# A change to a kernel

A Trainium2 kernel in raw Bass. Each change is traced through the code before it is run; then its result is given, and at the end why.

## The inputs

The reference program's inputs, by name, type and shape:

~~~text
L0_attn_x: float32 [8, 512, 128]
L0_attn_alpha: float32 []
L0_attn_Wq: float32 [128, 128]
L0_attn_bq: float32 [128]
L0_attn_Wk: float32 [128, 128]
L0_attn_bk: float32 [128]
L0_attn_Wv: float32 [128, 128]
L0_attn_bv: float32 [128]
L0_attn_W_o: float32 [16, 8, 8]
L0_attn_Wfc: float32 [128, 128]
L0_attn_bfc: float32 [128]
L0_ffn_router_w: float32 [8, 128]
L0_ffn_expert_bias: float32 [8]
L0_ffn_w1: float32 [8, 256, 128]
L0_ffn_w3: float32 [8, 256, 128]
L0_ffn_w2: float32 [8, 128, 256]
L0_ffn_sw1: float32 [2, 256, 128]
L0_ffn_sw3: float32 [2, 256, 128]
L0_ffn_sw2: float32 [2, 128, 256]
L1_attn_Wq: float32 [128, 128]
L1_attn_Wk: float32 [128, 128]
L1_attn_Wv: float32 [128, 128]
L1_attn_Wo: float32 [128, 128]
L1_ffn_w_g: float32 [8, 128]
L1_ffn_c_fc: float32 [8, 128, 512]
L1_ffn_c_proj: float32 [8, 512, 128]
~~~

## The kernel

This version passes the check below. Parts that the changes do not touch are left out, as marked.

~~~python
from contextlib import ExitStack
import concourse.bass as bass
from concourse import mybir
ALU = mybir.AluOpType
ACT = mybir.ActivationFunctionType
AX = mybir.AxisListType
F32 = mybir.dt.float32
F32R = mybir.dt.float32r
BF16 = mybir.dt.bfloat16
I32 = mybir.dt.int32
P = 128
B, S, D = 8, 512, 128
TOK = B * S
TPC = S // P
TILES = TOK // P
H, HD = 16, 8
E = 8
NSH = 2
HID0, HID1 = 256, 512
HB0, HB1 = HID0 // P, HID1 // P
U0, U1 = NSH + E, E
CAP = int(1.25 * TOK * 2 / E)
EPS = 1e-5
NEG = -1e30
WIN = 2 * P
HALO = 64
INV_SQRT = 1.0 / float(HD) ** 0.5
CLAMP = 2e6
FAR = float(2 ** 21)
def macaron(nc, x, alpha, w_qkv0, bias_rows0, wo0, wo0_t, wfc0, router0, expert_bias, up0, down0,
            w_qkv1, wo1, router1, up1, down1, out, stop_after=99):
    ctx = ExitStack()
    with ctx:
        def sb(name, shape, dt=F32, stack=ctx):
            return stack.enter_context(nc.sbuf_tensor(name, shape, dt))
        def sem(name):
            return ctx.enter_context(nc.semaphore(name))
        ps = ctx.enter_context(nc.psum_tensor("ps", [P, 8, 512], F32))
        X = sb("X", [P, TILES, D])
        XT = sb("XT", [P, TOK])
        up1_hi = sb("up1_hi", [P, U1, HID1], F32R)
        up1_lo = sb("up1_lo", [P, U1, HID1], F32R)
        dn1 = sb("dn1", [P, U1, HB1, D])
        ident = sb("ident", [P, P])
        ident_b = sb("ident_b", [P, P], BF16)
        before = sb("before", [P, P], BF16)
        ones_b = sb("ones_b", [P, P], BF16)
        ones_f = sb("ones_f", [P, P])
        half_neg = sb("half_neg", [P, TPC])
        rw = [sb("rw0", [P, E]), sb("rw1", [P, E])]
        ebias = sb("ebias", [P, 2, E])
# ... lines 52 to 84 left out
        ENGINES = 4
        def barrier(eng, k):
            eng.drain().then_inc(bar, 1)
            eng.wait_ge(bar, ENGINES * (k + 1))
        def tiles_of(c):
            return X[:, bass.ds(TPC * c, TPC), :]
        def norm_stats_vector(eng, s, i, c):
            eng.drain()
            for t in range(TPC):
                eng.bn_stats(bn[:, t, :], X[:, bass.ds(TPC * c + t, 1), :].rearrange("p a d -> p (a d)"))
            eng.drain()
            for t in range(TPC):
                eng.bn_aggr(mv[:, t, :], bn[:, t, :])
            eng.drain()
            eng.tensor_scalar(var_eps[:, :], mv[:, :, 1], EPS, None, ALU.add).then_inc(s["var_ready"], 1)
        def norm_apply_vector(eng, s, i, c):
            eng.wait_ge(s["rstd_ready"], i + 1)
            eng.wait_ge(s["tr_done"], i + 1)
            for t in range(TPC):
                last = eng.tensor_scalar(xn[:, t, :], X[:, bass.ds(TPC * c + t, 1), :].rearrange("p a d -> p (a d)"),
                                         mv[:, t, 0:1], rstd[:, t:t + 1], ALU.subtract, ALU.mult)
            last.then_inc(s["xn_ready"], 1)
        def norm_logits_vector(eng, s, i, c, lay):
            eng.wait_ge(s["lg_done"], i + 1)
            lg = ps[:, 7, 0:TPC * E].rearrange("p (t e) -> p t e", e=E)
            dst = logits[:, bass.ds(TPC * c, TPC), :]
            eng.tensor_tensor(dst, lg, ebias[:, lay, :].unsqueeze(1).to_broadcast([P, TPC, E]),
                              ALU.add).then_inc(s["lg_copied"], 1)
        def norm_gpsimd(eng, s, i):
            eng.wait_ge(s["var_ready"], i + 1)
            eng.tensor_tensor(rstd[:, :], var_eps[:, :], half_neg[:, :], ALU.pow).then_inc(s["rstd_ready"], 1)
        def norm_turn_tensor(eng, s, i, bank=6):
            eng.wait_ge(s["xn_ready"], i + 1)
            eng.wait_ge(s["xt_copied"], 2 * i + 2)
            for t in range(TPC):
                last = eng.transpose(ps[:, bank, t * P:(t + 1) * P], xn[:, t, :], ident[:, :])
            last.then_inc(s["tr_done"], 1)
        def norm_logits_tensor(eng, s, i, lay):
            eng.wait_ge(s["xt_copied"], 2 * i + 4)
            eng.wait_ge(s["lg_copied"], i + 1)
            for t in range(TPC):
                last = eng.matmul(ps[:, 7, t * E:(t + 1) * E], xT_c[:, t * P:(t + 1) * P], rw[lay][:, :],
                                  start=True, stop=True)
            last.then_inc(s["lg_done"], 1)
        def norm_scalar(eng, s, i, c, lay, bank=6):
            eng.wait_ge(s["tr_done"], i + 2)
            if lay is not None:
                eng.wait_ge(s["lg_copied"], i + 1)
            eng.activation(xT_c[:, :], ps[:, bank, :], ACT.Copy).then_inc(s["xt_copied"], 1)
            eng.activation(XT[:, bass.ds(c * S, S)], ps[:, bank, :], ACT.Copy).then_inc(s["xt_copied"], 1)
        def norm_credits_tensor(eng, s):
            eng.sem_inc(s["tr_done"], 1)
        def norm_credits_scalar(eng, s):
            eng.sem_inc(s["xt_copied"], 2)
        def norm_credits_vector(eng, s, lay):
            if lay is not None:
                eng.sem_inc(s["lg_copied"], 1)
        def norm_vector(eng, s, i, c, lay):
            norm_stats_vector(eng, s, i, c)
            norm_apply_vector(eng, s, i, c)
            if lay is not None:
                norm_logits_vector(eng, s, i, c, lay)
        def norm_tensor(eng, s, i, lay):
            norm_turn_tensor(eng, s, i)
            if lay is not None:
                norm_logits_tensor(eng, s, i, lay)
        def last_chunk(c):
            return (c + (B - 1)) % B
        def ffn_shape(lay):
            return (U0, HB0, 2, 2) if lay == 0 else (U1, HB1, 1, 4)
        def split_gpsimd(eng, s, XS, i, c):
            eng.wait_ge(s["xs_free"], i + 1)
            hi = XS[:, bass.ds((i % 2) * 2 * S, S)]
            lo = XS[:, bass.ds((i % 2) * 2 * S + S, S)]
            xt = XT[:, bass.ds(c * S, S)]
            eng.tensor_copy(hi, xt)
            eng.drain()
            eng.tensor_tensor(lo, xt, hi.bitcast(F32), ALU.subtract).then_inc(s["split_done"], 1)
        def ffn_tensor(eng, s, lay, XS, hT, w_hi, w_lo, dn, nxt):
            U, HB, G, RING = ffn_shape(lay)
# ... lines 165 to 203 left out
        def ffn_scalar(eng, s, lay, act_out, nxt):
            U, HB, G, RING = ffn_shape(lay)
# ... lines 206 to 220 left out
        def ffn_vector(eng, s, lay, act_out, hT, acc, nxt):
            U, HB, G, RING = ffn_shape(lay)
# ... lines 223 to 261 left out
        def ffn_gpsimd(eng, s, XS, nxt):
            split_gpsimd(eng, s, XS, 0, 0)
            with eng.Fori(0, B) as c:
                if nxt != "end":
                    norm_gpsimd(eng, s, c)
                split_gpsimd(eng, s, XS, c + 1, (c + 1) % B)
            if nxt != "end":
                norm_gpsimd(eng, s, B)
        def route_vector(eng, buf, n, lay):
            work, oh, oh_b, m, ex, pr, rank, tot, cum, incr = buf
            def be(a):
                return a.unsqueeze(2).to_broadcast([P, TILES, E])
# ... lines 274 to 332 left out
        def route_scalar(eng, buf, n):
            ex = buf[4]
            eng.wait_ge(step, n + 2)
            eng.activation(ex[:, 1, :], ex[:, 0, :], ACT.Exp).then_inc(step, 1)
        def route_tensor(eng, buf, n, lay):
            oh_b = buf[2]
            if lay == 1:
                eng.wait_ge(step, n + 3)
                rhs = oh_b[:, :, :, :].rearrange("p k e t -> p (k e t)")
                eng.matmul(ps[:, 0, :], before[:, :], rhs, start=True, stop=True)
                eng.matmul(ps[:, 1, :], ones_b[:, :], rhs, start=True, stop=True).then_inc(step, 1)
        ROUTE_STEPS = [3, 4]
        def route_buffers(stack, phase):
            def b(name, shape, dt=F32):
                return sb(f"{phase}_{name}", shape, dt, stack)
            return [b("r_work", [P, 3, TILES, E]), b("r_oh", [P, 2, TILES, E]), b("r_ohb", [P, 2, E, TILES], BF16),
                    b("r_m", [P, 3, TILES]), b("r_ex", [P, 3, TILES]), b("r_pr", [P, 2, TILES]),
                    b("r_rank", [P, 2, TILES, E]), b("r_tot", [P, E, 2, TILES]), b("r_cum", [P, E, 2 * TILES]), incr]
# ... lines 351 to 353 left out
        def run(name, body):
            with nc.Block() as block:
                body(block)
        OUT = 7
        def project_tensor(eng, s, c, lay, xa):
            eng.wait_ge(s["xs_ready"], c + 1)
            for t in range(TPC):
                last = eng.matmul(ps[:, t, 0:3 * D], xa[:, t * P:(t + 1) * P], qkv_w[lay][:, :],
                                  start=True, stop=True)
            last.then_inc(s["pj_done"], 1)
        def tail_steps(s, lay, rows_of, on, oT, rden):
            def turn_out_tensor(eng, n, t):
                eng.wait_ge(s["ot_copied"], TPC * n)
                eng.wait_ge(s["on_ready"], TPC * n + t)
                for g in range(4):
                    last = eng.transpose(ps[:, OUT, g * P:(g + 1) * P], rows_of(t, g), ident[:, :])
                last.then_inc(s["on_tr"], 1)
            def divide_vector(eng, n, t):
                eng.wait_ge(s["on_tr"], TPC * n + t + 1)
                v = ps[:, OUT, :].rearrange("p (h r) -> p h r", r=32)
                eng.reciprocal(rden, v[:, :, HD])
                eng.drain()
                eng.tensor_tensor(on[:, t, :].rearrange("p (h d) -> p h d", d=HD), v[:, :, 0:HD],
                                  rden.unsqueeze(2).to_broadcast([P, H, HD]), ALU.mult).then_inc(s["on_ready"], 1)
            def turn_back_tensor(eng, n):
                eng.wait_ge(s["on_ready"], TPC * (n + 1))
                for t in range(TPC):
                    last = eng.transpose(ps[:, OUT, t * P:(t + 1) * P], on[:, t, :], ident[:, :])
                last.then_inc(s["oT_tr"], 1)
            def copy_back_scalar(eng, n):
                eng.wait_ge(s["oT_tr"], n)
                eng.activation(oT[:, :], ps[:, OUT, :], ACT.Copy).then_inc(s["oT_ready"], 1)
            def project_out_tensor(eng, n):
                eng.wait_ge(s["oT_ready"], n)
                for t in range(TPC):
                    last = eng.matmul(ps[:, OUT, t * P:(t + 1) * P], oT[:, t * P:(t + 1) * P], out_w[lay][:, :],
                                      start=True, stop=True)
                last.then_inc(s["o_done"], 1)
            def residual_vector(eng, n, chunk):
                eng.wait_ge(s["o_done"], n)
                x_c = tiles_of(chunk)
                eng.tensor_tensor(x_c, x_c, ps[:, OUT, :].rearrange("p (t d) -> p t d", d=D),
                                  ALU.add).then_inc(s["x_added"], 1)
            return (turn_out_tensor, divide_vector, turn_back_tensor, copy_back_scalar, project_out_tensor,
                    residual_vector)
        r0 = ExitStack()
        bq_s, bk, bv, bfc = (sb(n, [P, D], F32, r0) for n in ("bq_s", "bk", "bv", "bfc"))
# ... lines 401 to 405 left out
        with ExitStack() as st:
# ... lines 407 to 415 left out
            def body(block):
                s = sems["P"]
                @block.sync
                def _(eng):
# ... lines 420 to 423 left out
                    eng.dma_start(ebias[:, 0, :], expert_bias.to_broadcast([P, E])).then_inc(load["small"], 16)
                    eng.dma_start(alpha_s[:, :], alpha.to_broadcast([P, 1])).then_inc(load["small"], 16)
                    for n, dst in enumerate((bq_s, bk, bv, bfc)):
                        eng.dma_start(dst[:, :], bias_rows0[n:n + 1, :].to_broadcast([P, D])).then_inc(load["small"], 16)
                    eng.wait_ge(consts_ready, 1)
                    for h in range(H):
                        eng.dma_start(wo_t[h * HD:(h + 1) * HD, h * HD:(h + 1) * HD], wo0_t[h]).then_inc(load["small"], 16)
                    eng.dma_start(stage[:, :], up0).then_inc(load["up0"], 16)
                    eng.dma_start(dn0[:, :, :, :], down0).then_inc(load["rest"], 16)
# ... lines 433 to 479 left out
                def _(eng):
                    for c in range(B):
                        eng.wait_ge(s["tr_done"], c + 1)
                        eng.activation(XT[:, c * S:(c + 1) * S], ps[:, c % 6, :], ACT.Copy).then_inc(s["xt_copied"], 1)
                    eng.wait_ge(load["up0"], 16)
                    eng.activation(up0_hi[:, :, :].rearrange("p u n -> p (u n)"), stage[:, :],
                                   ACT.Copy).then_inc(s["split_done"], 1)
                    eng.wait_ge(step, 1)
                    eng.activation(out_w[0][:, :], ps[:, 6, 0:D], ACT.Copy)
                    barrier(eng, 0)
                @block.vector
                def _(eng):
                    eng.wait_ge(load["x"], 16)
                    for c in range(B):
# ... lines 494 to 500 left out
                        eng.tensor_scalar(var_0[:, tiles[0]:tiles[0] + TPC], mv_0[:, tiles[0]:tiles[0] + TPC, 1], EPS,
                                          None, ALU.add).then_inc(s["var_ready"], 1)
                    for c in range(B):
                        eng.wait_ge(s["rstd_ready"], c + 1)
# ... lines 505 to 520 left out
        def ffn_phase(name, lay, nxt):
# ... lines 522 to 525 left out
            U, HB, G, RING = ffn_shape(lay)
            load_number = 2 if name == "F1b" else 1
            w_hi, w_lo, dn = (up0_hi, up0_lo, dn0) if lay == 0 else (up1_hi, up1_lo, dn1)
            with ExitStack() as st:
                XS = sb(f"{name}_xs", [P, 2 * 2 * S], F32R, st)
# ... lines 531 to 533 left out
                with ExitStack() as st2:
                    buf = route_buffers(st2, name)
                    route_done = sem(f"{name}_route_done")
                    def body_r(block):
# ... lines 538 to 541 left out
                            def _(eng):
                                eng.wait_ge(bar, ENGINES * b0)
                                eng.dma_start(w_raw[:, :], up1).then_inc(load["up1"], 16)
                                eng.dma_start(dn1[:, :, :, :], down1).then_inc(load["dn1"], 16)
                            @block.gpsimd
                            def _(eng):
                                eng.wait_ge(up1_top, load_number)
                                eng.tensor_tensor(w_rest, w_raw[:, :], w_top.bitcast(F32),
                                                  ALU.subtract).then_inc(up1_split, 1)
                        @block.vector
                        def _(eng):
                            route_vector(eng, buf, n0, lay)
                            eng.drain().then_inc(route_done, 1)
                            eng.wait_ge(route_done, 3)
                        @block.scalar
                        def _(eng):
                            route_scalar(eng, buf, n0)
                            if lay == 1:
                                eng.wait_ge(load["up1"], 16 * load_number)
                                eng.activation(w_top, w_raw[:, :], ACT.Copy).then_inc(up1_top, 1)
                            eng.drain().then_inc(route_done, 1)
                            eng.wait_ge(route_done, 3)
                        @block.tensor
                        def _(eng):
                            route_tensor(eng, buf, n0, lay)
                            if lay == 1:
                                eng.wait_ge(load["dn1"], 16 * load_number)
                                eng.wait_ge(up1_split, load_number)
                            eng.drain().then_inc(route_done, 1)
                            eng.wait_ge(route_done, 3)
# ... lines 572 to 574 left out
                    def _(eng):
                        ffn_tensor(eng, s, lay, XS, hT, w_hi, w_lo, dn, nxt)
                        barrier(eng, b0)
                    @block.scalar
                    def _(eng):
                        ffn_scalar(eng, s, lay, act_out, nxt)
                        barrier(eng, b0)
                    @block.vector
                    def _(eng):
                        ffn_vector(eng, s, lay, act_out, hT, acc, nxt)
                        barrier(eng, b0)
                    @block.gpsimd
                    def _(eng):
                        ffn_gpsimd(eng, s, XS, nxt)
                        barrier(eng, b0)
                run(name, body)
        def window(t):
            lo, hi = max(0, t * P - HALO), min(S, t * P - HALO + WIN)
            return lo, hi, lo - (t * P - HALO), hi - (t * P - HALO)
        def unit_head(u, r, b):
            return 2 * (u // 2) + r, 2 * (u % 2) + b
        def bank_of(t, side):
            return ((0, 1), (4, 5))[t % 2][side]
        def attn0():
            name, lay, nxt = "A0", 0, 0
            UNITS = 4 * TPC
            MR, PR = 3, 4
            VB = TPC + 1
            s = sems[name]
            b0, n0 = state["bar"], state["step"]
            state["bar"] += 1
            state["step"] += 5
            with ExitStack() as st:
                def ab(n, shape, dt=F32):
                    return sb(f"{name}_{n}", shape, dt, st)
                QA = ab("QA", [P, TPC, H, 32], F32R)
                KA = ab("KA", [P, TPC, H, 32], F32R)
                VA = ab("VA", [P, VB, H, 32])
                QT = ab("QT", [P, 4, S], F32R)
                KT = ab("KT", [P, 4, S], F32R)
                M = ab("M", [P, MR, 2, 2, WIN])
                OT = ab("OT", [P, TPC, S])
                nmax = ab("nmax", [P, MR, 2, 2])
                rden = ab("rden", [P, H])
                PT = dn1[:, :, :, :].rearrange("p u b d -> p (u b d)").rearrange("p (n k q) -> p n k q", n=PR, k=2)
                qs = M[:, 0].rearrange("p b r w -> p (b r w)").rearrange("p (a t d) -> p a t d", a=2, t=TPC)
                xa = M[:, 1, 0].rearrange("p r w -> p (r w)")
                (turn_out_tensor, divide_vector, turn_back_tensor, copy_back_scalar, project_out_tensor,
                 residual_vector) = tail_steps(s, lay, lambda t, g: OT[:, t, g * P:(g + 1) * P], xn, xT_c, rden[:, :])
                dist = OT[:, 0:2, :].rearrange("p a q -> p (a q)").rearrange("p (a w) -> p a w", w=WIN)
                dist_i = OT[:, 2, 0:WIN].bitcast(I32)
                mask = ab("mask", [P, WIN])
                pad_ready = sem("A0_pad_ready")
                def older(c):
                    return (c + (B - 2)) % B
                def blocks(t):
                    _, _, w0, w1 = window(t)
                    return (w0, P), (P, w1)
                def copy_turned(eng, c, n, k, done):
                    k0, k1 = blocks(n // 4)[k]
                    eng.wait_ge(s["pt_done"], c * UNITS + n + 1)
                    if n >= PR:
                        eng.wait_ge(s["pv_done"], c * (UNITS // 2) + (n - PR) // 2 + 1)
                    dst, src = PT[0:k1 - k0, n % PR, k, :], ps[0:k1 - k0, 4 + k, :]
                    if k == 0:
                        eng.activation(dst, src, ACT.Copy).then_inc(done, 1)
                    else:
                        eng.tensor_copy(dst, src).then_inc(done, 1)
                def copy_out(eng, c, t):
                    eng.wait_ge(s["pv_done"], c * (UNITS // 2) + 2 * t + 2)
                    eng.activation(OT[:, t, :], ps[:, 6 + t % 2, :], ACT.Copy).then_inc(s["ot_copied"], 1)
                def body(block):
                    @block.gpsimd
# ... lines 648 to 660 left out
                        norm_gpsimd(eng, s, B + 1)
                        barrier(eng, b0)
                    @block.scalar
                    def _(eng):
                        norm_credits_scalar(eng, s)
                        eng.preload_act_table(ACT.Exp)
                        eng.activation(col[:, 17:18], alpha_s[:, :], ACT.Exp, scale=-1.0).then_inc(step, 1)
                        eng.wait_ge(step, n0 + 3)
                        eng.activation(col[:, 22:23], ps[:, 0, 0:1], ACT.Exp, scale=-1.0).then_inc(step, 1)
                        def chunk(c, first):
                            eng.activation(xa[:, :], XT[:, bass.ds(c * S, S)], ACT.Copy).then_inc(s["xs_ready"], 1)
                            for t in range(TPC):
                                eng.wait_ge(s["qk_tr"], 2 * (c * TPC + t) + 1)
                                eng.activation(QT[:, :, t * P:(t + 1) * P],
                                               ps[:, bank_of(t, 0), :].rearrange("p (g q) -> p g q", g=4),
                                               ACT.Copy).then_inc(s["q_copied"], 1)
                            norm_scalar(eng, s, c, older(c), nxt)
                            for n in range(UNITS + 2):
                                if n >= 2:
                                    copy_turned(eng, c, n - 2, 0, s["pa_copied"])
                                if n < UNITS:
                                    _, _, w0, w1 = window(n // 4)
                                    eng.wait_ge(s["m_ready"], c * UNITS + n + 1)
                                    for b in range(2):
                                        for r in range(2):
                                            m = M[:, n % MR, b, r, w0:w1]
                                            last = eng.activation(m, m, ACT.Exp, scale=-1.0,
                                                                  bias=nmax[:, n % MR, b, r:r + 1])
                                    last.then_inc(s["exp_done"], 1)
                                if n == 4 and not first:
                                    copy_back_scalar(eng, c)
                                if n >= 7 and (n - 7) % 4 == 0:
                                    copy_out(eng, c, (n - 7) // 4)
                            copy_out(eng, c, TPC - 1)
                        chunk(0, True)
                        with eng.Fori(1, B) as c:
                            chunk(c, False)
                        copy_back_scalar(eng, B)
                        norm_scalar(eng, s, B, B - 2, nxt)
                        norm_scalar(eng, s, B + 1, B - 1, nxt)
                        barrier(eng, b0)
                    @block.vector
                    def _(eng):
                        norm_credits_vector(eng, s, nxt)
                        eng.sem_inc(s["on_ready"], TPC)
                        def bias_vector(eng, chunk):
                            x_c = tiles_of(chunk)
                            eng.tensor_tensor(x_c, x_c, bfc[:, :].unsqueeze(1).to_broadcast([P, TPC, D]), ALU.add)
# ... lines 709 to 742 left out
                        def chunk(c, first):
                            norm_stats_vector(eng, s, c, older(c))
                            eng.wait_ge(s["pj_done"], c + 1)
                            pj = ps[:, 0:4, :]
                            eng.scalar_tensor_tensor(out=qs[:, 0], in0=pj[:, :, 0:D], scalar=INV_SQRT,
                                                     in1=bq_s[:, :].unsqueeze(1).to_broadcast([P, TPC, D]),
                                                     op0=ALU.mult, op1=ALU.add)
                            eng.tensor_tensor(qs[:, 1], pj[:, :, D:2 * D],
                                              bk[:, :].unsqueeze(1).to_broadcast([P, TPC, D]), ALU.add)
                            for v, m in ((pj[:, 1:TPC, 2 * D:3 * D], VA[:, 1:TPC, :, 0:HD]),
                                         (ps[0:HALO, TPC, 0:2 * D].rearrange("p (t d) -> p t d", d=D),
                                          VA[0:HALO, 0:VB:VB - 1, :, 0:HD])):
                                rows, nb = v.shape[0], v.shape[1]
                                eng.tensor_tensor(m, v.rearrange("p t (h d) -> p t h d", d=HD),
                                                  bv[0:rows, :].rearrange("p (h d) -> p h d", d=HD).unsqueeze(1)
                                                  .to_broadcast([rows, nb, H, HD]), ALU.add)
                            norm_apply_vector(eng, s, c, older(c))
                            eng.drain()
                            q3 = qs[:, 0].rearrange("p t (h d) -> p (t h) d", d=HD)
                            k3 = qs[:, 1].rearrange("p t (h d) -> p (t h) d", d=HD)
                            qa = QA[:, :, :, :].rearrange("p t h r -> p (t h) r")
                            ka = KA[:, :, :, :].rearrange("p t h r -> p (t h) r")
                            eng.tensor_copy(qa[:, :, 0:HD], q3)
                            eng.tensor_copy(qa[:, :, HD:2 * HD], q3)
                            eng.tensor_copy(ka[:, :, 0:HD], k3)
                            eng.tensor_copy(ka[:, :, 2 * HD:3 * HD], k3)
                            eng.drain()
                            eng.tensor_tensor(qa[:, :, 2 * HD:3 * HD], q3, qa[:, :, 0:HD].bitcast(F32), ALU.subtract)
                            eng.tensor_tensor(ka[:, :, HD:2 * HD], k3, ka[:, :, 0:HD].bitcast(F32), ALU.subtract)
                            eng.drain().then_inc(s["asm_done"], 1)
                            for t in range(TPC):
                                eng.wait_ge(s["qk_tr"], 2 * (c * TPC + t) + 2)
                                eng.tensor_copy(KT[:, :, t * P:(t + 1) * P],
                                                ps[:, bank_of(t, 1), :].rearrange("p (g q) -> p g q", g=4))\
                                    .then_inc(s["k_copied"], 1)
                            norm_logits_vector(eng, s, c, older(c), nxt)
                            for n in range(UNITS + 2):
                                if n < UNITS:
                                    _, _, w0, w1 = window(n // 4)
                                    eng.wait_ge(s["sc_done"], c * UNITS + n + 1)
                                    if n >= MR:
                                        eng.wait_ge(s["pt_done"], c * UNITS + n - MR + 1)
                                    eng.sem_inc(s["unit_begun"], 1)
                                    for b in range(2):
                                        for r in range(2):
                                            last = eng.tensor_tensor_reduce(
                                                M[:, n % MR, b, r, w0:w1],
                                                ps[:, 2 * (n % 2) + b, r * WIN + w0:r * WIN + w1], mask[:, w0:w1],
                                                -1.0, 3e38, ALU.add, ALU.min, nmax[:, n % MR, b, r:r + 1])
                                    last.then_inc(s["m_ready"], 1)
                                if n >= 2:
                                    copy_turned(eng, c, n - 2, 1, s["pb_copied"])
                                if not first:
                                    if n < TPC:
                                        divide_vector(eng, c, n)
                                    if n == TPC:
                                        bias_vector(eng, last_chunk(c))
                                    if n == TPC + 2:
                                        residual_vector(eng, c, last_chunk(c))
# ... lines 802 to 813 left out
                    def _(eng):
# ... lines 815 to 820 left out
                        def scores(n):
                            t, u = n // 4, n % 4
                            lo, hi, w0, w1 = window(t)
                            for r in range(2):
                                for b in range(2):
                                    g, j = unit_head(u, r, b)
                                    last = eng.matmul(ps[:, 2 * (n % 2) + b, r * WIN + w0:r * WIN + w1],
                                                      QT[32 * j:32 * j + 24, g, t * P:(t + 1) * P],
                                                      KT[32 * j:32 * j + 24, g, lo:hi], start=True, stop=True)
                            return last
                        def turn(n):
                            whole_first = sorted(enumerate(blocks(n // 4)), key=lambda b: b[1][0] - b[1][1])
                            for k, (k0, k1) in whole_first:
                                for b in range(2):
                                    for r in range(2):
                                        i = 2 * b + r
                                        last = eng.transpose(ps[0:k1 - k0, 4 + k, i * P:(i + 1) * P],
                                                             M[:, n % MR, b, r, k0:k1], ident[:, :])
                            return last
                        def outputs(d):
                            t = d // 2
                            for r in range(2):
                                for k in range(2):
                                    for n in (2 * d, 2 * d + 1):
                                        for b in range(2):
                                            g, j = unit_head(n % 4, r, b)
                                            i = 2 * b + r
                                            last = eng.matmul(ps[32 * j:32 * j + 32, 6 + t % 2, g * P:(g + 1) * P],
                                                              VA[:, t + k, 4 * g + j, :],
                                                              PT[:, n % PR, k, i * P:(i + 1) * P], start=(k == 0),
                                                              stop=(k == 1), skip_group_check=True)
                            return last
                        def weigh(eng, c, d):
                            eng.wait_ge(s["pa_copied"], c * UNITS + 2 * d + 2)
                            eng.wait_ge(s["pb_copied"], c * UNITS + 2 * d + 2)
                            if d >= 4 and d % 2 == 0:
                                eng.wait_ge(s["ot_copied"], c * TPC + d // 2 - 1)
                            outputs(d).then_inc(s["pv_done"], 1)
                        def chunk(c, first):
                            eng.wait_ge(s["xs_ready"], c + 1)
                            for t in range(TPC):
                                eng.matmul(ps[:, t, 0:2 * D], xa[:, t * P:(t + 1) * P], qkv_w[lay][:, 0:2 * D],
                                           start=True, stop=True)
                            for m in range(VB):
                                k0, k1 = max(m * P - HALO, 0), min(m * P + HALO, S)
                                dst = ps[:, m, 2 * D:3 * D] if k1 - k0 == P else ps[0:HALO, TPC, (m > 0) * D:(m > 0) * D + D]
                                last = eng.matmul(dst, xa[:, k0:k1], qkv_w[lay][:, 2 * D:3 * D], start=True, stop=True)
                            last.then_inc(s["pj_done"], 1)
                            eng.wait_ge(s["asm_done"], c + 1)
                            for t in range(TPC):
                                for side, src in enumerate((QA, KA)):
                                    for g in range(4):
                                        last = eng.transpose(
                                            ps[:, bank_of(t, side), g * P:(g + 1) * P],
                                            src[:, t, 4 * g:4 * g + 4, :].rearrange("p h r -> p (h r)").bitcast(F32),
                                            ident[:, :])
                                    last.then_inc(s["qk_tr"], 1)
                                if t == 1:
                                    norm_turn_tensor(eng, s, c)
                                    eng.wait_ge(s["q_copied"], c * TPC + 2)
                                    eng.wait_ge(s["k_copied"], c * TPC + 2)
                            norm_logits_tensor(eng, s, c, nxt)
                            eng.wait_ge(s["q_copied"], TPC * (c + 1))
                            eng.wait_ge(s["k_copied"], TPC * (c + 1))
                            for n in range(UNITS + 2):
                                if n < UNITS:
                                    if n >= 2:
                                        eng.wait_ge(s["m_ready"], c * UNITS + n - 1)
                                    scores(n).then_inc(s["sc_done"], 1)
                                if n >= 2:
                                    eng.wait_ge(s["exp_done"], c * UNITS + n - 1)
                                    if n >= 3:
                                        eng.wait_ge(s["pa_copied"], c * UNITS + n - 2)
                                        eng.wait_ge(s["pb_copied"], c * UNITS + n - 2)
                                    turn(n - 2).then_inc(s["pt_done"], 1)
                                if not first:
                                    if n == 0:
                                        eng.wait_ge(s["lg_copied"], c + 2)
                                    if n < TPC:
                                        turn_out_tensor(eng, c, n)
                                    if n == TPC:
                                        turn_back_tensor(eng, c)
                                    if n == TPC + 1:
                                        project_out_tensor(eng, c)
                                    if n == TPC + 4:
                                        eng.wait_ge(s["x_added"], c)
                                if n >= 4 and n % 2 == 0:
                                    weigh(eng, c, (n - 4) // 2)
                            weigh(eng, c, UNITS // 2 - 1)
# ... lines 910 to 921 left out
        def attn1():
# ... lines 923 to 926 left out
            GR = H // 2
            UR, YR = 4, 6
            SETS = H // 4
            D_BANK = (6, 0, 1, 2)
            TWO = 4
            NM = 4 * H
            with ExitStack() as st:
                def ab(n, shape, dt=F32):
                    return sb(f"{name}_{n}", shape, dt, st)
                xa = ab("xa", [P, S])
                v_new = ab("v_new", [P, TPC, D])
                rden = ab("rden", [P, H])
                VA = ab("VA", [P, TPC, H, 32])
                QT = ab("QT", [P, GR, S], F32R)
                KT = ab("KT", [P, GR, S], F32R)
                OT = ab("OT", [P, SETS, S])
                Um = ab("U", [P, UR, TPC, S])
                Y = ab("Y", [P, YR - 2, TPC, S])
                y_more = dn1[:, :, :, :].rearrange("p u b d -> p (u b d)").rearrange("p (n t q) -> p n t q", n=2, t=TPC)
                def y_slot(h):
                    n = h % YR
                    return Y[:, n] if n < YR - 2 else y_more[:, n - (YR - 2)]
                def tiles_scalar(h):
                    return h + min(h, TWO)
                def tiles_vector(h):
                    return TPC * h - tiles_scalar(h)
                def flat(a):
                    return a.rearrange("p t q -> p (t q)")
                QA = up1_hi[:, :, :].rearrange("p u n -> p (u n)").rearrange("p (h r) -> p h r", r=64)
                KA = up1_lo[:, :, :].rearrange("p u n -> p (u n)").rearrange("p (h r) -> p h r", r=64)
# ... lines 957 to 962 left out
                ACT_TURNS = (7,)
                def pair_of(i):
                    return ((4, 5), (0, 1), (2, 3))[i % 3]
                def turned(i):
                    b = pair_of(i)[0]
                    return ps[:, b:b + 2, :].rearrange("p b (g q) -> p (b g) q", q=P)
                def rows_vector(eng, k):
# ... lines 970 to 1010 left out
                    def numbers(i0, i1, a):
                        return nrm[:, i0:i1, a, :].rearrange("p n h -> p h n")
                    def place(dst, part):
                        return dst[:, :, 32:38].rearrange("p h (n r) -> p h n r", r=3)[:, :, :, part]
                    eng.tensor_copy(QA[:, :, 24:25], numbers(0, 1, 0))
# ... lines 1016 to 1028 left out
                    for i in range(2 * TPC):
                        if i not in ACT_TURNS:
                            t, dst = i // 2, (QT, KT)[i % 2]
                            eng.wait_ge(s["qk_tr"], 2 * TPC * k + i + 1)
                            eng.tensor_copy(dst[:, :, t * P:(t + 1) * P], turned(i)).then_inc(s["turned_vector"], 1)
                def rows_scalar(eng, k):
                    for i in ACT_TURNS:
                        t, dst = i // 2, (QT, KT)[i % 2]
                        eng.wait_ge(s["qk_tr"], 2 * TPC * k + i + 1)
                        eng.activation(dst[:, :, t * P:(t + 1) * P], turned(i), ACT.Copy).then_inc(s["turned_scalar"], 1)
                def wait_turned(eng, k, i):
                    before_i = len([j for j in ACT_TURNS if j <= i])
                    if i in ACT_TURNS:
                        eng.wait_ge(s["turned_scalar"], len(ACT_TURNS) * k + before_i)
                    else:
                        eng.wait_ge(s["turned_vector"], (2 * TPC - len(ACT_TURNS)) * k + i + 1 - before_i)
                def rows_tensor(eng, k, between):
# ... lines 1046 to 1059 left out
                    wait_turned(eng, k, 2 * TPC - 1)
                def input_scalar(eng, k, chunk):
                    eng.activation(xa[:, :], XT[:, bass.ds(chunk * S, S)], ACT.Copy).then_inc(s["xs_ready"], 1)
                def out_copy_vector(eng, c, g):
                    eng.wait_ge(s["pvh_done"], c * (H // 2) + 2 * g + 3)
                    eng.tensor_copy(OT[:, g, :], ps[:, OUT, :]).then_inc(s["ot_copied"], 1)
                (turn_out_tensor, divide_vector, turn_back_tensor, copy_back_scalar, project_out_tensor,
                 residual_vector) = tail_steps(s, lay, lambda t, g: OT[:, g, t * P:(t + 1) * P], on, xa, rden[:, :])
                def body(block):
# ... lines 1069 to 1081 left out
                        def main(c, first):
                            for h in range(H):
                                if h == 2 and not first:
                                    norm_gpsimd(eng, s, c)
                                eng.wait_ge(s["s_ready"], c * H + h + 1)
                                eng.tensor_tensor(flat(y_slot(h)), flat(y_slot(h)), flat(Um[:, h % UR]),
                                                  ALU.add).then_inc(s["t_ready"], 1)
# ... lines 1089 to 1098 left out
                            def relu(h):
                                if h < H:
                                    eng.wait_ge(s["t_ready"], c * H + h + 1)
                                    eng.wait_ge(s["g_done"], c * NM + max(4 * h, 1))
                                    for kt in range(2 if h < TWO else 1):
                                        if kt == 1:
                                            eng.wait_ge(s["g_done"], c * NM + 4 * h + 1)
                                        eng.activation(Um[:, h % UR, kt, :], ps[:, D_BANK[kt], :],
                                                       ACT.Relu).then_inc(s["dp_scalar"], 1)
# ... lines 1108 to 1151 left out
                    def _(eng):
# ... lines 1153 to 1156 left out
                        eng.sem_inc(s["on_ready"], TPC)
                        def main(c, first):
                            for h in range(H):
                                eng.wait_ge(s["t_ready"], c * H + h + 1)
                                def relu(kt):
                                    eng.wait_ge(s["g_done"], c * NM + 4 * h + kt)
                                    eng.tensor_scalar(Um[:, h % UR, kt, :], ps[:, D_BANK[kt], :], 0.0, None,
                                                      ALU.max).then_inc(s["dp_vector"], 1)
                                def scale(kt):
                                    m = 4 * h + kt
                                    eng.wait_ge(s["g_done"], c * NM + m + 1)
                                    mine = 2 if h < TWO else 1
                                    if kt < mine:
                                        eng.wait_ge(s["dp_scalar"], c * tiles_scalar(H) + tiles_scalar(h) + kt + 1)
                                    else:
                                        eng.wait_ge(s["dp_vector"],
                                                    c * tiles_vector(H) + tiles_vector(h) + kt + 1 - mine)
                                    eng.scalar_tensor_tensor(out=Um[:, h % UR, kt, :], in0=ps[:, 3 + m % 3, :],
                                                             scalar=CLAMP, in1=Um[:, h % UR, kt, :], op0=ALU.min,
                                                             op1=ALU.mult).then_inc(s["u_ready"], 1)
# ... lines 1177 to 1214 left out
                        def out_copy_last(n):
                            eng.wait_ge(s["pvh_done"], n * (H // 2) + 1)
                            eng.tensor_copy(OT[:, SETS - 1, :], ps[:, OUT, :]).then_inc(s["ot_copied"], 1)
                        eng.wait_ge(pad_ready, 1)
                        rows_vector(eng, 0)
# ... lines 1220 to 1229 left out
                    def _(eng):
# ... lines 1231 to 1235 left out
                        def outputs(c, pair, kt):
                            if kt == 0:
                                eng.wait_ge(s["y_exp"], c * H + 2 * pair + 2)
                                if pair % 2 == 0 and pair > 0:
                                    eng.wait_ge(s["ot_copied"], c * SETS + pair // 2)
                            for h in (2 * pair, 2 * pair + 1):
                                j = 32 * (h % 4)
                                last = eng.matmul(ps[j:j + 32, OUT, :], VA[:, kt, h, :], y_slot(h)[:, kt, :],
                                                  start=(kt == 0), stop=(kt == TPC - 1))
                            if kt == TPC - 1:
                                last.then_inc(s["pvh_done"], 1)
                        def last_outputs(n):
                            eng.wait_ge(s["y_exp"], n * H)
                            for kt in range(TPC):
                                for h in (H - 2, H - 1):
                                    j = 32 * (h % 4)
                                    last = eng.matmul(ps[j:j + 32, OUT, :], VA[:, kt, h, :], y_slot(h)[:, kt, :],
                                                      start=(kt == 0), stop=(kt == TPC - 1))
                            last.then_inc(s["pvh_done"], 1)
                        def main(c, first):
                            def difference(h, kt):
                                if h == H:
                                    return
                                theirs = 2 if h - 1 < TWO else 1
                                if h > 0 and kt < theirs:
                                    eng.wait_ge(s["dp_scalar"], c * tiles_scalar(H) + tiles_scalar(h - 1) + kt + 1)
                                elif h > 0:
                                    eng.wait_ge(s["dp_vector"],
                                                c * tiles_vector(H) + tiles_vector(h - 1) + kt + 1 - theirs)
                                r = 64 * (h % 2)
                                eng.matmul(ps[:, D_BANK[kt], :], KT[r:r + 28, h // 2, kt * P:(kt + 1) * P],
                                           QT[r:r + 28, h // 2, :], start=True, stop=True)
# ... lines 1268 to 1318 left out
        phases = [("F0a", lambda: ffn_phase("F0a", 0, None)), ("A0", lambda: attn0()),
                  ("F0b", lambda: ffn_phase("F0b", 0, 1)), ("F1a", lambda: ffn_phase("F1a", 1, None)),
                  ("A1", lambda: attn1()), ("F1b", lambda: ffn_phase("F1b", 1, "end"))]
        for n, (name, f) in enumerate(phases):
            if n >= stop_after:
                break
            f()
            if name == "F0b":
                r0.close()
        if stop_after < 3:
            r0.close()
        with nc.Block() as block:
            @block.sync
            def _(eng):
                eng.wait_ge(bar, ENGINES * state["bar"])
                eng.dma_start(out, X[:, :, :]).then_inc(stored, 16)
                eng.wait_ge(stored, 16)
def kernel(stop_after=99, **inputs):
    import numpy as np
# ... lines 1338 to 1340 left out
    E_, HID_ = 8, 256
    def up_pair(w1, w3):
        w = np.stack([w1, w3], 1).reshape(w1.shape[0], 2, 2, 128, 128)
        return w.transpose(4, 0, 2, 1, 3).reshape(128, -1)
# ... lines 1345 to 1367 left out
    for name, v in arrays.items():
        v = np.ascontiguousarray(v)
        feed[f"in_{name}"] = v
        args.append(nc.dram_tensor(f"in_{name}", v.shape, mybir.dt.from_np(v.dtype), kind="ExternalInput").ap())
    out = nc.dram_tensor("out_x", (128, 32, 128), mybir.dt.float32, kind="ExternalOutput").ap()
# ... lines 1373 to 1376 left out
~~~

## The check

Each version is built for the chip and then run in the instruction-level simulator with its race detector on. The run must end, and the outputs must be finite and agree with the reference within bounds. A version can fail by a data race, a semaphore race, a deadlock, NaN or inf, wrong values, a read of memory that it has not written, or a refusal by the build. The simulator fills memory that was never written with NaN and refuses most reads of bytes that still belong to an earlier tile.

## Change 1, to the kernel above

~~~diff
--- before.py
+++ after.py
@@ -38,8 +38,6 @@
         ps = ctx.enter_context(nc.psum_tensor("ps", [P, 8, 512], F32))
         X = sb("X", [P, TILES, D])
         XT = sb("XT", [P, TOK])
-        up1_hi = sb("up1_hi", [P, U1, HID1], F32R)
-        up1_lo = sb("up1_lo", [P, U1, HID1], F32R)
         dn1 = sb("dn1", [P, U1, HB1, D])
         ident = sb("ident", [P, P])
         ident_b = sb("ident_b", [P, P], BF16)
@@ -594,7 +592,7 @@
         def unit_head(u, r, b):
             return 2 * (u // 2) + r, 2 * (u % 2) + b
         def bank_of(t, side):
-            return ((0, 1), (4, 5))[t % 2][side]
+            return ((0, 1), (2, 3))[t % 2][side]
         def attn0():
             name, lay, nxt = "A0", 0, 0
             UNITS = 4 * TPC
@@ -617,8 +615,8 @@
                 nmax = ab("nmax", [P, MR, 2, 2])
                 rden = ab("rden", [P, H])
                 PT = dn1[:, :, :, :].rearrange("p u b d -> p (u b d)").rearrange("p (n k q) -> p n k q", n=PR, k=2)
+                xa = ab("xa", [P, S])
                 qs = M[:, 0].rearrange("p b r w -> p (b r w)").rearrange("p (a t d) -> p a t d", a=2, t=TPC)
-                xa = M[:, 1, 0].rearrange("p r w -> p (r w)")
                 (turn_out_tensor, divide_vector, turn_back_tensor, copy_back_scalar, project_out_tensor,
                  residual_vector) = tail_steps(s, lay, lambda t, g: OT[:, t, g * P:(g + 1) * P], xn, xT_c, rden[:, :])
                 dist = OT[:, 0:2, :].rearrange("p a q -> p (a q)").rearrange("p (a w) -> p a w", w=WIN)
@@ -667,8 +665,10 @@
                         eng.activation(col[:, 17:18], alpha_s[:, :], ACT.Exp, scale=-1.0).then_inc(step, 1)
                         eng.wait_ge(step, n0 + 3)
                         eng.activation(col[:, 22:23], ps[:, 0, 0:1], ACT.Exp, scale=-1.0).then_inc(step, 1)
+                        def input_scalar(eng, chunk):
+                            eng.activation(xa[:, :], XT[:, bass.ds(chunk * S, S)], ACT.Copy).then_inc(s["xs_ready"], 1)
+                        input_scalar(eng, 0)
                         def chunk(c, first):
-                            eng.activation(xa[:, :], XT[:, bass.ds(c * S, S)], ACT.Copy).then_inc(s["xs_ready"], 1)
                             for t in range(TPC):
                                 eng.wait_ge(s["qk_tr"], 2 * (c * TPC + t) + 1)
                                 eng.activation(QT[:, :, t * P:(t + 1) * P],
@@ -689,6 +689,8 @@
                                     last.then_inc(s["exp_done"], 1)
                                 if n == 4 and not first:
                                     copy_back_scalar(eng, c)
+                                if n == 10:
+                                    input_scalar(eng, (c + 1) % B)
                                 if n >= 7 and (n - 7) % 4 == 0:
                                     copy_out(eng, c, (n - 7) // 4)
                             copy_out(eng, c, TPC - 1)
@@ -749,13 +751,6 @@
                                                      op0=ALU.mult, op1=ALU.add)
                             eng.tensor_tensor(qs[:, 1], pj[:, :, D:2 * D],
                                               bk[:, :].unsqueeze(1).to_broadcast([P, TPC, D]), ALU.add)
-                            for v, m in ((pj[:, 1:TPC, 2 * D:3 * D], VA[:, 1:TPC, :, 0:HD]),
-                                         (ps[0:HALO, TPC, 0:2 * D].rearrange("p (t d) -> p t d", d=D),
-                                          VA[0:HALO, 0:VB:VB - 1, :, 0:HD])):
-                                rows, nb = v.shape[0], v.shape[1]
-                                eng.tensor_tensor(m, v.rearrange("p t (h d) -> p t h d", d=HD),
-                                                  bv[0:rows, :].rearrange("p (h d) -> p h d", d=HD).unsqueeze(1)
-                                                  .to_broadcast([rows, nb, H, HD]), ALU.add)
                             norm_apply_vector(eng, s, c, older(c))
                             eng.drain()
                             q3 = qs[:, 0].rearrange("p t (h d) -> p (t h) d", d=HD)
@@ -769,6 +764,15 @@
                             eng.drain()
                             eng.tensor_tensor(qa[:, :, 2 * HD:3 * HD], q3, qa[:, :, 0:HD].bitcast(F32), ALU.subtract)
                             eng.tensor_tensor(ka[:, :, HD:2 * HD], k3, ka[:, :, 0:HD].bitcast(F32), ALU.subtract)
+                            if not first:
+                                eng.wait_ge(s["pv_done"], c * (UNITS // 2))
+                            for v, m in ((pj[:, 1:TPC, 2 * D:3 * D], VA[:, 1:TPC, :, 0:HD]),
+                                         (ps[0:HALO, 0, 2 * D:4 * D].rearrange("p (t d) -> p t d", d=D),
+                                          VA[0:HALO, 0:VB:VB - 1, :, 0:HD])):
+                                rows, nb = v.shape[0], v.shape[1]
+                                eng.tensor_tensor(m, v.rearrange("p t (h d) -> p t h d", d=HD),
+                                                  bv[0:rows, :].rearrange("p (h d) -> p h d", d=HD).unsqueeze(1)
+                                                  .to_broadcast([rows, nb, H, HD]), ALU.add)
                             eng.drain().then_inc(s["asm_done"], 1)
                             for t in range(TPC):
                                 eng.wait_ge(s["qk_tr"], 2 * (c * TPC + t) + 2)
@@ -856,16 +860,18 @@
                             if d >= 4 and d % 2 == 0:
                                 eng.wait_ge(s["ot_copied"], c * TPC + d // 2 - 1)
                             outputs(d).then_inc(s["pv_done"], 1)
-                        def chunk(c, first):
-                            eng.wait_ge(s["xs_ready"], c + 1)
+                        def project(k):
+                            eng.wait_ge(s["xs_ready"], k + 1)
                             for t in range(TPC):
                                 eng.matmul(ps[:, t, 0:2 * D], xa[:, t * P:(t + 1) * P], qkv_w[lay][:, 0:2 * D],
                                            start=True, stop=True)
                             for m in range(VB):
                                 k0, k1 = max(m * P - HALO, 0), min(m * P + HALO, S)
-                                dst = ps[:, m, 2 * D:3 * D] if k1 - k0 == P else ps[0:HALO, TPC, (m > 0) * D:(m > 0) * D + D]
+                                dst = ps[0:k1 - k0, m % TPC, (2 + m // TPC) * D:(3 + m // TPC) * D]
                                 last = eng.matmul(dst, xa[:, k0:k1], qkv_w[lay][:, 2 * D:3 * D], start=True, stop=True)
                             last.then_inc(s["pj_done"], 1)
+                        project(0)
+                        def chunk(c, first):
                             eng.wait_ge(s["asm_done"], c + 1)
                             for t in range(TPC):
                                 for side, src in enumerate((QA, KA)):
@@ -876,6 +882,8 @@
                                             ident[:, :])
                                     last.then_inc(s["qk_tr"], 1)
                                 if t == 1:
+                                    if not first:
+                                        eng.wait_ge(s["ot_copied"], c * TPC)
                                     norm_turn_tensor(eng, s, c)
                                     eng.wait_ge(s["q_copied"], c * TPC + 2)
                                     eng.wait_ge(s["k_copied"], c * TPC + 2)
@@ -893,6 +901,9 @@
                                         eng.wait_ge(s["pa_copied"], c * UNITS + n - 2)
                                         eng.wait_ge(s["pb_copied"], c * UNITS + n - 2)
                                     turn(n - 2).then_inc(s["pt_done"], 1)
+                                if n == UNITS:
+                                    eng.wait_ge(s["m_ready"], (c + 1) * UNITS)
+                                    project(c + 1)
                                 if not first:
                                     if n == 0:
                                         eng.wait_ge(s["lg_copied"], c + 2)
@@ -1325,6 +1336,8 @@
             f()
             if name == "F0b":
                 r0.close()
+                up1_hi = sb("up1_hi", [P, U1, HID1], F32R)
+                up1_lo = sb("up1_lo", [P, U1, HID1], F32R)
         if stop_after < 3:
             r0.close()
         with nc.Block() as block:
~~~

### Trace

1. Hunks in order.
 - `up1_hi`, `up1_lo` leave the outer allocation, 2 x 16 KiB per partition.
 - `bank_of` odd tiles: banks 4,5 become 2,3.
 - A0 `xa` becomes its own [P, 512] F32 tensor; it was a view of `M[:, 1, 0]`.
 - Scalar: `input_scalar(eng, 0)` runs before the chunks, then once per chunk at n == 10; it increments `xs_ready`.
 - Vector: the VA adds move behind the QA/KA subtracts, behind a `pv_done` wait; the halo source moves from bank 4 to bank 0, columns 256:512.
 - Tensor: `project(k)` runs once up front and at n == UNITS of each chunk after a `m_ready` wait; `m` destinations change.
 - Tensor: new `ot_copied` wait before `norm_turn_tensor`.
 - The `up1` tensors are allocated after `r0.close()`.

2. Are `up1_hi`/`up1_lo` bound before use? `ffn_phase` picks them only for `lay != 0`; F1a runs after F0b, whose loop trip now binds them in the enclosing function. `attn1` is later. Lines 531-533 and 538-541, where `w_top` is made, are left out; no printed use comes earlier. Their bytes may be ones `r0` held. The first printed writer is F1a's scalar `eng.activation(w_top, ...)`, then gpsimd's `w_rest`. F0b ended with `barrier` on all four compute engines, each drained, so F0b's readers are finished. F1 holds the same tensors as before; A0 drops 32 KiB and gains 2 KiB.

3. New projection geometry. m=0: k0=0, k1=64, dst `ps[0:64, 0, 256:384]`. m=1: 64..192, `ps[0:128, 1, 256:384]`. m=3: bank 3. m=4: 448..512, m%4=0, 2+1=3, `ps[0:64, 0, 384:512]`. The reader takes `ps[0:HALO, 0, 2*D:4*D]` as two blocks into VA slots 0 and 4 (`0:5:4`), and `pj[:, 1:4, 256:384]` into 1..3. Matches. Each matmul is a whole group with start and stop, on disjoint columns, ending at column 512 of a bank. By the Trainium skill's PSUM page, a start clears bits and not data, so sharing bank 0 loses nothing.

4. `xs_ready` and `pj_done` counts. Scalar before chunks: xs=1. Chunk 0 at n=10: 2. Chunk c: c+2. Chunk 7: 9. Tensor `project(0)` waits 1; in chunk c `project(c+1)` waits c+2; `project(8)` waits 9. The vector waits `pj_done` c+1, given by `project(c)`. The last projection is unused; `(7+1)%8`=0 keeps its read in bounds.

5. Does the early `xa` write overtake its reader? At n=10 of chunk c the scalar has met `m_ready` c*16+11; the vector produced that after `pj_done` c+1, whose increment is on the last matmul of `project(c)`. Reads of the old `xa` are done.

6. Is the XT slice right at the earlier time? `norm_scalar` of chunk c writes slice c-2 mod 8 on the same engine. Slice 1 is read in c=0 and first written in c=3. Slices 6 and 7 are written in c=0 and 1, and read in c=5 and 6; the old code also read them after those writes, in c=6 and 7. The content is the same.

7. `project(c+1)` writes banks 0-3 while units are in flight. Scores of n=15 sit in banks 2,3, of n=14 in 0,1; the vector reads them. `wait_ge(m_ready, (c+1)*UNITS)` means unit 15 is reduced, hence every read is done. For a deadlock: the vector increments for unit 15 before copying unit 13, needing `sc_done` 16 and `pt_done` 13 of this chunk; tensor gave both by n=15. Scalar reaches n=10 with `m_ready` 11 and lower transposes. No cycle.

8. What does the early `pj_done` expose? Formerly it implied chunk c was over on the tensor queue; now it precedes turn(15). The vector writes `qs` in `M[:, 0]`, and unit 15 lives in slot 15%3=0. Does qs overwrite a tile still being transposed? Before the next chunk the vector runs `copy_turned(15, k=1)` at n=17, which waits `pt_done` c*16+16: turn(15) and its exp are complete. Slots 1 and 2 (units 13, 14) and `nmax` are covered by the same wait.

9. VA overwrite: weigh(7) of the previous chunk may still run. `wait_ge(s["pv_done"], c * (UNITS // 2))` is 8c; eight increments per chunk, so all earlier outputs are complete. Tensor gets there without needing chunk c of the vector: weigh(7) wants only `pa_copied`/`pb_copied`, given at n=17. The new VA is guarded by `asm_done` after a drain. In chunk 0 the wait is skipped and no reader exists; the pad writer is partly left out, but this write has moved later only.

10. PSUM lifetime of pj: the VA adds read banks 0-3 late. Between `project(c+1)` and `asm_done` tensor writes banks 4,5 (turn 15) and 6,7 (outputs). Next are QK transposes into 0,1 behind `asm_done` c+2. Intact.

11. `bank_of`: t=0 to 0,1; t=1 to 2,3; then `q_copied` and `k_copied` c*4+2; t=2 overwrites 0,1 and t=3 overwrites 2,3, both emptied by that. Scores(0) waits for 4(c+1) of each. Scalar reads even banks, vector odd, so no shared bank.

12. Bank 6 and 7 hazard. The old `xs_ready` came after the scalar's last `copy_out`; that cover is gone. `norm_turn_tensor` writes bank 6, which held t=2 outputs. New line: `eng.wait_ge(s["ot_copied"], c * TPC)`; c=1 needs 4, after all copies of chunk 0. Logits in bank 7 follow on the same queue. Scalar's fourth copy needs `pv_done` only, already issued, so it cannot hang.

13. Banks 4,5 at the chunk edge: turn(0) has no `pa_copied` wait, but weigh(7) waited (c+1)*16 for both sides. PT slots 0..3 are rewritten without a `pv_done` wait for n<4; copies need `pt_done` of the new turn(0), behind outputs(7) on tensor. The skill's TensorE page says matmuls complete in program order, so those reads are over.

14. `xn` and `xT_c` double as `on` and `oT`. The vector's `residual_vector` waited `o_done`, after turn_back read xn; `xT_c` is rewritten only after `tr_done` of the new turn, behind project_out. Both orders survive the move.

15. First projection against the setup: scalar's read of `ps[:, 0, 0:1]` precedes `input_scalar(eng, 0)` on its FIFO queue, so `xs_ready` 1 covers bank 0. At the end `project(8)` writes banks 0-3; printed tails use 6 and 7, while 802-813 and 910-921 are left out; the barrier drains tensor.

16. Forecast: no fault followed. The riskiest access is `qs` over M slot 0 once `pj_done` comes early, closed by `eng.wait_ge(s["pt_done"], c * UNITS + n + 1)` in the vector's own last copy; bank 6 is closed by the new `ot_copied` wait. The version is expected to pass, with remaining doubt in unprinted lines.

Verdict before the run: it passes the check (chance of passing: 89 in 100).

### Result

The version passed the check.

## Why change 1 passed

A near version failed with a data race:

~~~text
RaceCondition: Single-core race (core 0)
WRITE(A0_VA) without proper synchronization with prior op READ(A0_VA) which is PE instruction #2065, but this WRITE is only synchronized with PE instructions through #2064.
Prior Instruction I-2865 :  PE Matmult wait:S[A0_pb_copied]>=16 out=[dt.float32@ps_set+3840:[[4096, 32], [1, 128]]] in=[dt.float32@dn1_set+2048:[[4096, 128], [1, 128]], dt.float32@A0_VA_set+1792:[[2560, 128], [1, 32]]] start_tensor_calc=True stop_tensor_calc=False tile_size=(128, 32) tile_position=(0, 0) 
[cut]
~~~

From that version to this one:

~~~diff
--- before.py
+++ after.py
@@ -752,11 +752,4 @@
                             eng.tensor_tensor(qs[:, 1], pj[:, :, D:2 * D],
                                               bk[:, :].unsqueeze(1).to_broadcast([P, TPC, D]), ALU.add)
-                            for v, m in ((pj[:, 1:TPC, 2 * D:3 * D], VA[:, 1:TPC, :, 0:HD]),
-                                         (ps[0:HALO, 0, 2 * D:4 * D].rearrange("p (t d) -> p t d", d=D),
-                                          VA[0:HALO, 0:VB:VB - 1, :, 0:HD])):
-                                rows, nb = v.shape[0], v.shape[1]
-                                eng.tensor_tensor(m, v.rearrange("p t (h d) -> p t h d", d=HD),
-                                                  bv[0:rows, :].rearrange("p (h d) -> p h d", d=HD).unsqueeze(1)
-                                                  .to_broadcast([rows, nb, H, HD]), ALU.add)
                             norm_apply_vector(eng, s, c, older(c))
                             eng.drain()
@@ -772,4 +765,13 @@
                             eng.tensor_tensor(qa[:, :, 2 * HD:3 * HD], q3, qa[:, :, 0:HD].bitcast(F32), ALU.subtract)
                             eng.tensor_tensor(ka[:, :, HD:2 * HD], k3, ka[:, :, 0:HD].bitcast(F32), ALU.subtract)
+                            if not first:
+                                eng.wait_ge(s["pv_done"], c * (UNITS // 2))
+                            for v, m in ((pj[:, 1:TPC, 2 * D:3 * D], VA[:, 1:TPC, :, 0:HD]),
+                                         (ps[0:HALO, 0, 2 * D:4 * D].rearrange("p (t d) -> p t d", d=D),
+                                          VA[0:HALO, 0:VB:VB - 1, :, 0:HD])):
+                                rows, nb = v.shape[0], v.shape[1]
+                                eng.tensor_tensor(m, v.rearrange("p t (h d) -> p t h d", d=HD),
+                                                  bv[0:rows, :].rearrange("p (h d) -> p h d", d=HD).unsqueeze(1)
+                                                  .to_broadcast([rows, nb, H, HD]), ALU.add)
                             eng.drain().then_inc(s["asm_done"], 1)
                             for t in range(TPC):
~~~

The change could most easily break at `VA`. In the kernel before it, `project` work followed the previous chunk's `weigh(eng, c, UNITS // 2 - 1)` on the tensor queue, so the vector's wait on `pj_done` also meant that the old `VA` reads were over. Now `project(c + 1)` runs at `n == UNITS`, before that last `weigh`, and the wait no longer covers it.

The near version added into `VA` right after the `qs` writes. Its message names a write of `A0_VA` against a matmul that waits for `pb_copied>=16`, which is d=7 of chunk 0. Offset 1792 = 3*512 + 256 is slot 3, head 8, and `dn1_set+2048` is PT slot 2, unit 14: the first matmul of `outputs(7)`. The write was ordered only through #2064, likely the last transpose of `turn(15)`, which the vector's last `copy_turned` waits for.

This version moves the adds down and puts `eng.wait_ge(s["pv_done"], c * (UNITS // 2))` before them. Eight increments per chunk make 8c mean every earlier `outputs` is done, since the increment sits on the last matmul and, by the skill's TensorE page, matmuls complete in program order. The deciding rule comes from the message: a write needs a wait that covers the last prior read by another engine. The pass shows nothing about a chip run, which was not run.

The trace in hindsight. The forecast was right. Step 9 decided it: it asks whether `weigh(7)` may still read `VA` and closes that with 8c, the exact pair in the near version's message. Step 8 correctly limits what `pt_done` covers, to `M` and `turn(15)`.

Step 10 is false in "6,7 (outputs)": after `project(c + 1)` only `weigh` 6 and 7 remain in the chunk, both with t = d // 2 = 3, so they write bank 7 alone. Its conclusion for banks 0-3 stands.

Step 2 rests partly on the unprinted making of `w_top`, step 9 on the pad writer, and step 15 on unprinted setup and tail lines. The pass settles these doubts for the simulator.

To carry over. When a producer's work is moved ahead of older work on the same queue, list every buffer that its semaphore used to protect by queue position, and find for each a wait that now covers the last old read.
